# A change to a kernel

A Trainium2 kernel in raw Bass. Each change is traced through the code before it is run; then its result is given, and at the end why.

## The inputs

From the reference program:

~~~python
kernel_name = 'mk_macaron_d1_jaxref_r8_c410d8'
_drawn_inputs = setup_inputs
def setup_inputs(seed: int=0):
    np.random.seed(seed)
    _w = jnp.asarray
    def _L0_attn_setup():
        import jax, jax.numpy as jnp
        import numpy as np
        D_MODEL = 256
        GN_EPS = 1e-05
        key = jax.random.key(seed)
        ks = jax.random.split(key, 6)
        B, T, D = (4, 256, D_MODEL)
        s = 1.0 / np.sqrt(D)
        return {'x': jax.random.normal(ks[0], (B, T, D), dtype=jnp.float32), 'Wr': jax.random.normal(ks[1], (D, D), dtype=jnp.float32) * s, 'Wk': jax.random.normal(ks[2], (D, D), dtype=jnp.float32) * s, 'Wv': jax.random.normal(ks[3], (D, D), dtype=jnp.float32) * s, 'Wo': jax.random.normal(ks[4], (D, D), dtype=jnp.float32) * s, 'decay': jnp.ones((D,), dtype=jnp.float32) * 0.99, 'gn_weight': jnp.ones((D,), dtype=jnp.float32), 'gn_bias': jnp.zeros((D,), dtype=jnp.float32)}
    _L0_attn_in = _L0_attn_setup()
    def _L0_ffn_setup():
        import jax, jax.numpy as jnp
        import numpy as np
        from jax import lax
        B, S, H = (1, 256, 256)
        E, I, TOP_K = (64, 64, 8)
        SHARED_I = 64
        key = jax.random.key(seed)
        ks = jax.random.split(key, 8)
        sc = 0.02
        return {'hidden_states': jax.random.normal(ks[0], (B, S, H), jnp.float32), 'router_w': jax.random.normal(ks[1], (E, H), jnp.float32) * sc, 'gate_up_proj': jax.random.normal(ks[2], (E, 2 * I, H), jnp.float32) * sc, 'down_proj': jax.random.normal(ks[3], (E, H, I), jnp.float32) * sc, 'shared_gate_w': jax.random.normal(ks[4], (SHARED_I, H), jnp.float32) * sc, 'shared_up_w': jax.random.normal(ks[5], (SHARED_I, H), jnp.float32) * sc, 'shared_down_w': jax.random.normal(ks[6], (H, SHARED_I), jnp.float32) * sc, 'shared_expert_gate_w': jax.random.normal(ks[7], (1, H), jnp.float32) * sc}
    _L0_ffn_in = _L0_ffn_setup()
    _d = {'L0_attn_x': _L0_attn_in['x'], 'L0_attn_Wr': _L0_attn_in['Wr'], 'L0_attn_Wk': _L0_attn_in['Wk'], 'L0_attn_Wv': _L0_attn_in['Wv'], 'L0_attn_Wo': _L0_attn_in['Wo'], 'L0_attn_decay': _L0_attn_in['decay'], 'L0_attn_gn_weight': _L0_attn_in['gn_weight'], 'L0_attn_gn_bias': _L0_attn_in['gn_bias'], 'L0_ffn_router_w': _L0_ffn_in['router_w'], 'L0_ffn_gate_up_proj': _L0_ffn_in['gate_up_proj'], 'L0_ffn_down_proj': _L0_ffn_in['down_proj'], 'L0_ffn_shared_gate_w': _L0_ffn_in['shared_gate_w'], 'L0_ffn_shared_up_w': _L0_ffn_in['shared_up_w'], 'L0_ffn_shared_down_w': _L0_ffn_in['shared_down_w'], 'L0_ffn_shared_expert_gate_w': _L0_ffn_in['shared_expert_gate_w']}
    _x0 = _d['L0_attn_x']
    _d['L0_attn_x'] = jax.random.normal(jax.random.fold_in(jax.random.key(seed), 1), (4, 1024, 256), dtype=_x0.dtype)
    del _x0
    return _d
def setup_inputs(seed=0):
    import zlib
    import numpy as np
    out = dict(_drawn_inputs(seed))
    spreads = {'L0_attn_decay': (0.9900000095367432, 0.2),
     'L0_attn_gn_weight': (1.0, 0.2),
     'L0_attn_gn_bias': (0.0, 0.1)}
    factors = {'L0_ffn_router_w': 8.0,
     'L0_ffn_gate_up_proj': 8.0,
     'L0_ffn_down_proj': 8.0,
     'L0_ffn_shared_gate_w': 8.0,
     'L0_ffn_shared_up_w': 8.0,
     'L0_ffn_shared_down_w': 8.0,
     'L0_ffn_shared_expert_gate_w': 8.0}
    for name, (base, spread) in spreads.items():
        noise = np.random.default_rng([zlib.crc32(name.encode()), seed]).standard_normal(out[name].shape)
        drawn = base * np.exp(spread * noise) if base else spread * noise
        out[name] = jnp.asarray(drawn.astype(out[name].dtype))
    for name, factor in factors.items():
        out[name] = (out[name] * factor).astype(out[name].dtype)
    return out
~~~

## The kernel

This version passes the check below. Parts that the changes do not touch are left out, as marked.

~~~python
from contextlib import ExitStack, contextmanager
import concourse.bass as bass
from concourse import mybir
F32 = mybir.dt.float32
F32R = mybir.dt.float32r
ALU = mybir.AluOpType
ACT = mybir.ActivationFunctionType
AX_X = mybir.AxisListType.X
P = 128
D = 256
KC = D // P
B, T = 4, 1024
TILES = T // P
CH = 512
CHUNKS = T // CH
E, I, TOPK = 64, 64, 8
COLS = E + 1
PAIRS = E // 2 + 1
SLOTS = 3
STEPS = PAIRS // SLOTS
PAIR_W = 4 * P + D
QUAD = TILES // CHUNKS
TAIL = STEPS - TILES
BLOCKS = 2 * B
EPS = 1e-5
GOLD = 16
FIRST_PRODUCTS = ((0, 0), (0, 1), (1, 0))
assert PAIRS == STEPS * SLOTS and TAIL == SLOTS
SPLIT_CREDIT = SLOTS
DOWN_CREDIT = 4
WEIGHTED_CREDIT = 2 * SLOTS
HIDDEN_CREDIT = 2
ONE = 1
class Count:
    def __init__(self, start=0):
        self.base, self.off = start, 0
    def at(self, more=0):
        return self.base + (self.off + more) if self.off + more else self.base
    def up(self):
        self.off += 1
        return self.at()
@contextmanager
def counted_loop(eng, times, counts, per):
    before = [(c.base, c.off) for c in counts]
    with eng.Fori(0, times) as i:
        for c, (base, off), k in zip(counts, before, per):
            c.base, c.off = base + i * k + off, 0
        yield i
        for c, k in zip(counts, per):
            assert c.off == k, (c.off, k)
    for c, (base, off), k in zip(counts, before, per):
        c.base, c.off = base, off + times * k
def build(nc, x, w_pairs, w_router, w_attn, decay, gn, eye, pos, out):
    with ExitStack() as ctx:
        def sb(name, shape, dt=F32):
            return ctx.enter_context(nc.sbuf_tensor(name, shape, dt))
        def bank(name):
            return ctx.enter_context(nc.psum_tensor(name, [P, CH], F32))
        def sem(name):
            return ctx.enter_context(nc.semaphore(name))
        X = sb("X", [P, B * TILES, D])
# ... lines 62 to 67 left out
        hid = sb("hid", [P, 2, CH])
        hi_h = sb("hi_h", [P, 2, CH], F32R)
# ... lines 70 to 101 left out
        r_s = sb("r_s", [P, CH])
        k_s = sb("k_s", [P, CH])
        carry = sb("carry", [P, KC])
        state = sb("state", [P, KC, T])
        half_scale = sb("half_scale", [P, KC, T])
        inv = sb("inv", [P, KC, T])
        hi_n = sb("hi_n", [P, KC, CH], F32R)
        lo_n = sb("lo_n", [P, KC, CH], F32R)
        ones = sb("ones", [P, 1])
        mean_w = sb("mean_w", [P, P])
        par = sb("par", [P, 3, KC])
        bn24 = sb("bn24", [P, 4, 6])
        gstat = sb("gstat", [P, 8])
        aff = sb("aff", [P, 2, KC])
        O = [[bank(f"O{m}{c}") for c in range(CHUNKS)] for m in range(KC)]
        G, U, S0, S1 = bank("G"), bank("U"), bank("S0"), bank("S1")
        comb_d = nc.dram_tensor("comb_scratch", (2, COLS, T), F32).ap()
        raw_a = state[:, :, :].rearrange("p k t -> p (k t)")
        pos_b = ffn_o[:, 0, :]
        first_z = state[:, :, :].rearrange("p k t -> p (k t)").rearrange("p (t c) -> p t c", c=D)
        first_zt = ffn_o
        first_banks = [G, U, O[0][0], O[0][1]]
        x_in = [sem(f"x_in{b}") for b in range(B)]
        consts_in = [sem(f"consts_in{i}") for i in range(6)]
        w_in = [sem(f"w_in{i}") for i in range(SLOTS)]
        weight_in = [sem(f"weight_in{i}") for i in range(SLOTS)]
        w_hi, w_split = sem("w_hi"), sem("w_split")
        gate_done, up_done, down_done = sem("gate_done"), sem("up_done"), sem("down_done")
        silu_done, gated, weighted, hid_hi, hidden = (sem(n) for n in ("silu_done", "gated", "weighted", "hid_hi", "hidden"))
        out_done = sem("out_done")
        s0_full, s0_used, s1_full, s1_used = (sem(n) for n in ("s0_full", "s0_used", "s1_full", "s1_used"))
        first_full, first_zt_done, first_low = sem("first_full"), sem("first_zt_done"), sem("first_low")
        mean_done = sem("mean_done")
        var_done, rstd_done, z_done, z_hi = sem("var_done"), sem("rstd_done"), sem("z_done"), sem("z_hi")
        ex_in, ex_done, comb_done, comb_out = (sem(n) for n in ("ex_in", "ex_done", "comb_done", "comb_out"))
        dve_link, act_link = sem("dve_link"), sem("act_link")
        mem_set, exponent_set = sem("mem_set"), sem("exponent_set")
        var_a_done, rstd_a_done, za_done, za_hi = sem("var_a_done"), sem("rstd_a_done"), sem("za_done"), sem("za_hi")
        k_scaled = sem("k_scaled")
        part_done, spread_done, group_rstd, affine, normed, n_split = (
            sem(n) for n in ("part_done", "spread_done", "group_rstd", "affine", "normed", "n_split"))
        a_hi, a_lo, table_done, table_in, decay_done = sem("a_hi"), sem("a_lo"), sem("table_done"), sem("table_in"), sem("decay_done")
        stored, last_stored = sem("stored"), sem("last_stored")
        F_AT = {False: (0, 1, 2, 3), True: (0, 2, 5, 7)}
        L_AT = {False: (0, 1, 2, 3), True: (0, 3, 6, 9)}
        A_AT = ((0, 1), (1, 1), (1, 2), (0, 3))
        K_AT, V_AT, R_AT = (4, 6), (4, 7), (5, 8)
        QUAD_USES = {False: (4, 4), True: (8, 10)}
        COMB_AT = {False: (0, 0), True: (0, 2)}
        MEAN_AT, VAR_AT = 0, 1
        WO_AT = (1, 3)
        OUT_AT = {False: (1, 1), True: (3, 5)}
        USES = {a: tuple(CHUNKS * QUAD_USES[a][i] + OUT_AT[a][i] + CHUNKS for i in range(2)) for a in (False, True)}
        TABLE_PARTS = 8
        UNITS = 2 * SLOTS
        FIRST = (ONE + 2, ONE + 2)
        def walk(eng, block, counts=(), quiet=(), busy=()):
            at = FIRST
            block(0, 0, at, True, False)
            at = tuple(x + y for x, y in zip(at, USES[False]))
            with counted_loop(eng, B, list(counts), list(busy)) as b:
                block(b + 1, (b + 1) % B, tuple(x + b * y for x, y in zip(at, USES[True])), True, True)
            at = tuple(x + B * y for x, y in zip(at, USES[True]))
            with counted_loop(eng, 2, list(counts), list(quiet)) as b:
                block(b + B + 1, b + 1, tuple(x + b * y for x, y in zip(at, USES[False])), True, False)
            at = tuple(x + 2 * y for x, y in zip(at, USES[False]))
            block(BLOCKS - 1, B - 1, at, False, False)
# ... lines 169 to 171 left out
        def _(sp):
            def load_w(pair, n, p):
                sp.wait_ge(w_split, n + 1)
                sp.dma_start(raw_w[:, p, :], w_pairs[pair]).then_inc(w_in[p], GOLD)
            def step(k, j, seam=False, final=False):
                s = k * STEPS + j
                for p in range(SLOTS):
                    n = s * SLOTS + p
                    if not (seam and p > 0):
                        load_w(j * SLOTS + p + 2, n + 2, (p + 2) % SLOTS)
                    elif not final:
                        load_w(p - 1, n + 2, p - 1)
                    if p == 0 and isinstance(j, int) and j == 0:
                        sp.wait_ge(comb_out, GOLD * (k + 1))
                    sp.wait_ge(weighted, 2 * n + 2)
                    for half in range(2):
                        e = E if (seam and p == SLOTS - 1) else (j * SLOTS + p) * 2 + half
                        sp.dma_start(weight_b[half * I:(half + 1) * I, p, :],
                                     comb_d[bass.ds(k % 2, 1), bass.ds(e, 1), :]
                                     .rearrange("o e t -> (o e) t").to_broadcast([I, T])).then_inc(weight_in[p], GOLD)
            def block(k, fb, at, prep, attn):
                step(k, 0)
                with sp.Fori(1, STEPS - 1) as j:
                    step(k, j)
                step(k, STEPS - 1, True, not prep)
            sp.dma_start(X[:, 0:TILES, :], x[0].rearrange("(t p) c -> p t c", p=P)).then_inc(x_in[0], GOLD)
            sp.dma_start(par[:, 0, :], decay).then_inc(consts_in[4], GOLD)
            sp.dma_start(pos_b, pos.to_broadcast([P, T])).then_inc(consts_in[3], GOLD)
            sp.dma_start(ident[:], eye).then_inc(consts_in[0], GOLD)
            sp.dma_start(router[:], w_router).then_inc(consts_in[1], GOLD)
            load_w(0, 0, 0)
            load_w(1, 1, 1)
            sp.dma_start(par[:, 1:3, :], gn).then_inc(consts_in[5], GOLD)
            for b in range(1, B):
                sp.dma_start(X[:, b * TILES:(b + 1) * TILES, :],
                             x[b].rearrange("(t p) c -> p t c", p=P)).then_inc(x_in[b], GOLD)
            sp.wait_ge(first_full, len(first_banks))
            sp.dma_start(raw_a, w_attn).then_inc(consts_in[2], GOLD)
            walk(sp, block)
            end = tuple(f + 4 * a + 3 * n for f, a, n in zip(FIRST, USES[True], USES[False]))
            for c in range(CHUNKS):
                for g, used in enumerate((s0_used, s1_used)):
                    sp.wait_ge(used, end[g] + c + 1)
                    t = c * QUAD + g * 2
                    sp.dma_start(out[B - 1, t * P:(t + 2) * P, :].rearrange("(t p) c -> p t c", p=P),
                                 X[:, (B - 1) * TILES + t:(B - 1) * TILES + t + 2, :]).then_inc(last_stored, GOLD)
            sp.wait_ge(last_stored, 2 * CHUNKS * GOLD)
        @block_ctx.gpsimd
        def _(pool):
# ... lines 221 to 228 left out
            def split_lo(s, p):
                n = s * SLOTS + p
                pool.wait_ge(w_hi, n + 1)
                pool.tensor_tensor(lo_w[:, p, :], raw_w[:, p, :], hi_w[:, p, :].bitcast(F32),
                                   ALU.subtract).then_inc(w_split, 1)
            def rstd_of(j, n, tiles):
                pool.wait_ge(var_done, tiles)
                pool.tensor_tensor(rstd[:, bass.ds(j, n)], ve[:, bass.ds(j, n)], mhalf[:, 0:n], ALU.pow).then_inc(rstd_done, 1)
            def attend(k, at, c, q):
                batch = k - 1
                if q < QUAD:
                    pool.wait_ge(var_a_done, batch * TILES + c * QUAD + q + 1)
                    pool.tensor_tensor(rstd_a[:, q:q + 1], ve_a[:, q:q + 1], mhalf[:, 0:1], ALU.pow).then_inc(rstd_a_done, 1)
                if q in (6, 8):
                    m = (6, 8).index(q)
                    pool.wait_ge(s0_used, at[0] + K_AT[m] + 1)
                    pool.wait_ge(table_done, KC * TABLE_PARTS)
                    pool.tensor_tensor(k_s[:], k_s[:], inv[:, m, bass.ds(c * CH, CH)], ALU.mult).then_inc(k_scaled, 1)
            def block(k, fb, at, prep, attn):
                s = k * STEPS
                if prep:
# ... lines 250 to 264 left out
                for i in range(TAIL):
                    for p in range(SLOTS):
                        if prep or (i, p) < (TAIL - 1, 1):
                            split_lo(s + TILES + i + (p + 2) // SLOTS, (p + 2) % SLOTS)
                        if attn and (i, p) == (0, 2):
                            pool.wait_ge(s1_used, at[1] + CHUNKS * QUAD_USES[True][1] + VAR_AT + 1)
                            pool.tensor_tensor(gstat[:, 6:7], gstat[:, 5:6], mhalf[:, 0:1], ALU.pow).then_inc(group_rstd, 1)
            def store(b, at):
                pool.wait_ge(s0_used, at[0])
                pool.wait_ge(s1_used, at[1])
                pool.dma_start(out[bass.ds(b, 1), :, :].rearrange("o (t p) c -> p (o t) c", p=P),
                               X[:, bass.ds(b * TILES, TILES), :]).then_inc(stored, GOLD)
            rstd_of(0, TILES, TILES)
            split_lo(0, 0)
            split_lo(0, 1)
            walk(pool, block)
            pool.wait_ge(stored, (B - 1) * GOLD)
        @block_ctx.scalar
        def _(act):
            def split_hi(s, p):
                n = s * SLOTS + p
                act.wait_ge(w_in[p], GOLD * (s + 1))
                act.wait_ge(down_done, 2 * n)
                nc.scalar.activation(hi_w[:, p, :], raw_w[:, p, :], ACT.Copy).then_inc(w_hi, 1)
            def silu(s, p, c, shared=False):
                u = s * UNITS + 2 * p + c
                act.wait_ge(gate_done, u + 1)
                act.wait_ge(hidden, u + HIDDEN_CREDIT - 1)
                src, dst = (slice(0, I), slice(I, P)) if shared else (slice(0, P), slice(0, P))
                nc.scalar.activation(hid[dst, c, :], G[src, :], ACT.Silu).then_inc(silu_done, 1)
            def high_z(zp, j, s0_at):
                act.wait_ge(s0_full, s0_at + 1)
                nc.scalar.activation(hi_z[:, zp, :, bass.ds(j * P, P)],
                                     S0[:, 0:D].rearrange("p (k t) -> p k t", k=KC), ACT.Copy).then_inc(z_hi, 1)
            def exps(k):
                act.wait_ge(ex_in, 2 * k + 2)
                nc.scalar.activation(ex[:], ex[:], ACT.Exp).then_inc(ex_done, 1)
            def store_comb(k, s0_at, s1_at):
                act.wait_ge(s0_used, s0_at + 1)
                act.wait_ge(s1_used, s1_at + 1)
                act.dma_start(comb_d[bass.ds(k % 2, 1)].rearrange("o e t -> (o e) t"), comb_t[:]).then_inc(comb_out, GOLD)
            def out_copy(k, c, s1_before):
                act.wait_ge(down_done, DOWN_CREDIT + 2 * PAIRS * (k + 1) - (1 - c))
                act.wait_ge(s1_full, s1_before)
                for m in range(KC):
                    nc.scalar.activation(ffn_o[:, m, c * CH:(c + 1) * CH], O[m][c][:], ACT.Copy, scale=0.5).then_inc(out_done, 1)
            def attend(k, at, c, q):
                batch = k - 1
# ... lines 313 to 327 left out
            def normalise_batch(c):
                for m in range(KC):
                    nc.scalar.activation(state[:, m, c * CH:(c + 1) * CH], state[:, m, c * CH:(c + 1) * CH], ACT.Identity,
                                         bias=aff[:, 1, m:m + 1], scale=aff[:, 0, m:m + 1]).then_inc(normed, 1)
            def attention_hi(w):
                act.wait_ge(consts_in[2], GOLD)
                nc.scalar.activation(hi_a[:, bass.ds(w, 1)].rearrange("p w k n -> p (w k n)"),
                                     raw_a[:, bass.ds(w * KC * D, KC * D)], ACT.Copy).then_inc(a_hi, 1)
            def pair(s, i, p, mid=None, shared=False):
                split_hi(s + (p + 2) // SLOTS, (p + 2) % SLOTS)
                nxt = (s + (p + 1) // SLOTS, (p + 1) % SLOTS)
                silu(*nxt, 0, shared)
                if mid:
                    mid()
                silu(*nxt, 1, shared)
            def block(k, fb, at, prep, attn):
                s = k * STEPS
                if prep:
# ... lines 346 to 351 left out
                                def mid():
                                    if p == 1:
                                        high_z((k + 1) % 2, c * QUAD + i, atc[0] + F_AT[attn][i])
                                    if attn:
                                        attend(k, atc, c, i * SLOTS + p)
# ... lines 357 to 388 left out
                if prep:
                    silu(s + 1, 0, 1)
            act.wait_ge(consts_in[4], GOLD)
            nc.scalar.activation(par[:, 0, :], par[:, 0, :], ACT.Sigmoid).then_inc(act_link, 1)
            act.wait_ge(decay_done, 1)
            nc.scalar.activation(par[:, 0, :], par[:, 0, :], ACT.Ln).then_inc(act_link, 1)
            act.wait_ge(act_link, 2)
            act.wait_ge(consts_in[3], GOLD)
            for m in range(KC):
                nc.scalar.activation(half_scale[:, m, :], pos_b, ACT.Exp, scale=par[:, 0, m:m + 1]).then_inc(table_in, 1)
# ... lines 399 to 401 left out
            for i, S in enumerate(first_banks):
                act.wait_ge(first_full, i + 1)
                for t in range(2):
                    src = S[:, t * D:(t + 1) * D].rearrange("p (k t) -> p k t", k=KC)
                    tok = slice((2 * i + t) * P, (2 * i + t + 1) * P)
                    nc.scalar.activation(first_zt[:, :, tok], src, ACT.Copy).then_inc(first_zt_done, 1)
                for t in range(2):
                    src = S[:, t * D:(t + 1) * D].rearrange("p (k t) -> p k t", k=KC)
                    tok = slice((2 * i + t) * P, (2 * i + t + 1) * P)
                    nc.scalar.activation(hi_z[:, 0, :, tok], src, ACT.Copy).then_inc(z_hi, 1)
            exps(0)
            silu(0, 0, 0)
# ... lines 414 to 417 left out
        def _(dve):
            link = Count()
            def linked(ins):
                ins.then_inc(dve_link, 1)
                dve.wait_ge(dve_link, link.up())
            def stats(t, mean_to, ve_to, done):
                linked(nc.vector.bn_stats(bn6[:], X[:, bass.ds(t, 1), :].rearrange("p o c -> p (o c)")))
                nc.vector.tensor_copy(relay[:], bn6[:, 0:1])
                linked(nc.vector.bn_aggr(mv[:], bn6[:]))
                nc.vector.tensor_copy(mean_to, mv[:, 0:1]).then_inc(mean_done, 1)
                nc.vector.tensor_scalar(ve_to, mv[:, 1:2], EPS, None, ALU.add).then_inc(done, 1)
            def ffn_stats(t, j):
                stats(t, mean[:, bass.ds(j, 1)], ve[:, bass.ds(j, 1)], var_done)
            def normalise(t, j, rounds, s0_before):
                dve.wait_ge(rstd_done, rounds)
                dve.wait_ge(s0_full, s0_before)
                nc.vector.tensor_scalar(z[:], X[:, bass.ds(t, 1), :].rearrange("p o c -> p (o c)"), mean[:, bass.ds(j, 1)],
                                        rstd[:, bass.ds(j, 1)], ALU.subtract, ALU.mult).then_inc(z_done, 1)
            def low_z(zp, j, tile, s1_before):
                dve.wait_ge(z_hi, tile + 1)
                src = S0[:, 0:D].rearrange("p (k t) -> p k t", k=KC)
                nc.vector.tensor_tensor(lo_z[:, zp, :, bass.ds(j * P, P)], src,
                                        hi_z[:, zp, :, bass.ds(j * P, P)].bitcast(F32), ALU.subtract)
                dve.wait_ge(s1_full, s1_before)
                nc.vector.tensor_copy(zt[:], src).then_inc(s0_used, 1)
            def take_logits(j, s1_at):
                dve.wait_ge(s1_full, s1_at + 1)
                nc.vector.tensor_copy(logit[:, bass.ds(j, 1), :].rearrange("p o e -> p (o e)"),
                                      S1[:, 0:COLS]).then_inc(s1_used, 1)
            def route_in(s1_at):
                dve.wait_ge(s1_used, s1_at)
                linked(nc.vector.tensor_reduce(row_max[:], logit[:, :, 0:E], AX_X, ALU.max))
                nc.vector.tensor_tensor(ex[:, :, 0:E], logit[:, :, 0:E],
                                        row_max[:].rearrange("p (t o) -> p t o", o=1).to_broadcast([P, TILES, E]),
                                        ALU.subtract).then_inc(ex_in, 1)
                nc.vector.tensor_scalar(ex[:, :, E:COLS], logit[:, :, E:COLS], -1.0, None, ALU.mult).then_inc(ex_in, 1)
            def route_out(k, part):
                if part == 0:
# ... lines 456 to 463 left out
                if part == 1:
                    dve.wait_ge(dve_link, link.at())
                    nc.vector.tensor_reduce(tot[:], top[:], AX_X, ALU.add).then_inc(dve_link, 1)
                    link.up()
                if part == 2:
                    for j in range(TILES):
                        nc.vector.match_replace(rest[:, j, :], top[:, j, :], ex[:, j, 0:E], 0.0).then_inc(dve_link, 1)
                        link.up()
                if part == 3:
                    dve.wait_ge(dve_link, link.at())
                    linked(nc.vector.reciprocal(rtot[:], tot[:]))
                    linked(nc.vector.tensor_tensor(comb[:, :, 0:E], ex[:, :, 0:E], rest[:], ALU.subtract))
                    nc.vector.tensor_tensor(comb[:, :, 0:E], comb[:, :, 0:E],
                                            rtot[:].rearrange("p (t o) -> p t o", o=1).to_broadcast([P, TILES, E]),
                                            ALU.mult).then_inc(comb_done, 1)
            def take_comb(k, s0_at, s1_at):
                if not isinstance(k, int) or k > 0:
                    dve.wait_ge(comb_out, GOLD * k)
                for h, (full, used, S, at) in enumerate(((s0_full, s0_used, S0, s0_at), (s1_full, s1_used, S1, s1_at))):
                    dve.wait_ge(full, at + 1)
                    nc.vector.tensor_copy(comb_t[:, h * CH:(h + 1) * CH], S[0:COLS, :]).then_inc(used, 1)
            def unit(s, p, c, shared=False):
                u = s * UNITS + 2 * p + c
                rows = slice(I, P) if shared else slice(0, P)
                h, up, high = hid[rows, c, :], (G if shared else U)[rows, :], hi_h[rows, c, :]
                low = hi_h[0:I, c, :] if shared else lo_h[:, c, :]
                dve.wait_ge(up_done, u + 1)
                dve.wait_ge(silu_done, u + 1)
                nc.vector.tensor_tensor(h, h, up, ALU.mult).then_inc(gated, 1)
                dve.wait_ge(gated, u + 1)
                if c == 0:
                    dve.wait_ge(weight_in[p], 2 * GOLD * (s + 1))
                nc.vector.tensor_tensor(h, h, weight_b[rows, p, c * CH:(c + 1) * CH], ALU.mult).then_inc(weighted, 1)
                dve.wait_ge(weighted, u + 1 + WEIGHTED_CREDIT)
                dve.wait_ge(down_done, u + 3)
                nc.vector.tensor_copy(high, h).then_inc(hid_hi, 1)
                dve.wait_ge(hid_hi, u + 1)
                nc.vector.tensor_tensor(low, h, high.bitcast(F32), ALU.subtract).then_inc(hidden, 1)
            def add_to_x(b, c, at0, at1):
                for g, (full, used, S, at) in enumerate(((s0_full, s0_used, S0, at0), (s1_full, s1_used, S1, at1))):
                    xt = X[:, bass.ds(b * TILES + c * QUAD + g * 2, 2), :]
                    dve.wait_ge(full, at + 1)
                    nc.vector.tensor_tensor(xt, xt, S[:].rearrange("p (t c) -> p t c", t=2), ALU.add).then_inc(used, 1)
            def attend_x(k, at, c, q):
                batch = k - 1
                st = bass.ds(c * CH, CH)
                if q < QUAD:
                    stats(batch * TILES + c * QUAD + q, mean_a[:, q:q + 1], ve_a[:, q:q + 1], var_a_done)
# ... lines 512 to 525 left out
            def attend_y(k, at, c, q):
# ... lines 527 to 544 left out
                if q in (6, 9):
                    m = (6, 9).index(q)
                    dve.wait_ge(k_scaled, (batch * CHUNKS + c) * KC + m + 1)
                    dve.wait_ge(s1_full, at[1] + V_AT[m] + 1)
                    nc.vector.tensor_tensor(state[:, m, bass.ds(c * CH, CH)], k_s[:], S1[:], ALU.mult).then_inc(s1_used, 1)
            def split_n(c, m, k):
                dve.wait_ge(normed, 4 * (k - 1) + 2 * c + m + 1)
                src = state[:, m, c * CH:(c + 1) * CH]
                linked(nc.vector.tensor_copy(hi_n[:, m, :], src))
                nc.vector.tensor_tensor(lo_n[:, m, :], src, hi_n[:, m, :].bitcast(F32), ALU.subtract).then_inc(n_split, 1)
            def attend_tail(k, at, tail, pos):
                batch = k - 1
                if pos == (0, 1):
                    nc.vector.tensor_copy(relay[:], bn24[:, 0, 0:1])
                    nc.vector.bn_aggr(gstat[:, 0:2], bn24[:].rearrange("p a s -> p (a s)")).then_inc(part_done, 1)
                if pos == (1, 1):
                    dve.wait_ge(s1_full, tail[1] + MEAN_AT + 1)
                    nc.vector.tensor_copy(gstat[:, 2:3], S1[:, 0:1]).then_inc(s1_used, 1)
                    dve.wait_ge(s1_used, tail[1] + MEAN_AT + 1)
                    linked(nc.vector.tensor_tensor(gstat[:, 3:4], gstat[:, 0:1], gstat[:, 2:3], ALU.subtract))
                    nc.vector.tensor_scalar(gstat[:, 4:5], gstat[:, 3:4], gstat[:, 3:4], gstat[:, 1:2],
                                            ALU.mult, ALU.add).then_inc(spread_done, 1)
                if pos == (2, 1):
                    dve.wait_ge(s1_full, tail[1] + VAR_AT + 1)
                    nc.vector.tensor_scalar(gstat[:, 5:6], S1[:, 0:1], EPS, None, ALU.add).then_inc(s1_used, 1)
                if pos == (3, 0):
                    dve.wait_ge(group_rstd, k)
                    linked(nc.vector.tensor_scalar(aff[:, 0, :], par[:, 1, :], gstat[:, 6:7], None, ALU.mult))
                    linked(nc.vector.tensor_scalar(gstat[:, 6:8], aff[:, 0, :], gstat[:, 2:3], None, ALU.mult))
                    nc.vector.tensor_tensor(aff[:, 1, :], par[:, 2, :], gstat[:, 6:8], ALU.subtract).then_inc(affine, 1)
                if pos[0] in (4, 6):
                    split_n((pos[0] - 4) // 2, pos[1], k)
                if pos[0] in (5, 7) and pos[1] == 1:
                    c = (pos[0] - 5) // 2
                    add_to_x(batch, c, tail[0] + WO_AT[0] + c, tail[1] + WO_AT[1] + c)
            def block(k, fb, at, prep, attn):
                s = k * STEPS
                nb = (fb + 1) % B if isinstance(k, int) or attn else fb + 1
# ... lines 583 to 642 left out
                add_to_x(fb, 1, out_at[0] + 1, out_at[1] + 1)
                dve.wait_ge(s0_used, out_at[0] + CHUNKS)
                dve.wait_ge(s1_used, out_at[1] + CHUNKS)
            def make_tables(m, part):
                cols = slice(part * (T // TABLE_PARTS), (part + 1) * (T // TABLE_PARTS))
                scale, inverse = (a[:, bass.ds(m, 1), cols].rearrange("p o t -> p (o t)") for a in (half_scale, inv))
                linked(nc.vector.tensor_scalar(inverse, scale, 1e-10, None, ALU.max))
                nc.vector.tensor_copy(relay[:], ones[:])
                linked(nc.vector.reciprocal(inverse, inverse))
                nc.vector.tensor_scalar(scale, scale, 0.5, None, ALU.mult).then_inc(table_done, 1)
            def attention_lo(w):
                dve.wait_ge(a_hi, w + 1)
                nc.vector.tensor_tensor(lo_a[:, bass.ds(w, 1)].rearrange("p w k n -> p (w k n)"),
                                        raw_a[:, bass.ds(w * KC * D, KC * D)],
                                        hi_a[:, bass.ds(w, 1)].rearrange("p w k n -> p (w k n)").bitcast(F32),
                                        ALU.subtract).then_inc(a_lo, 1)
            ROUTE_LINKS = 1 + 5 + 2 * TILES
            CHUNK_LINKS = {False: 2 * QUAD, True: 2 * QUAD + 2 * QUAD + 5 * KC}
            quiet = CHUNKS * CHUNK_LINKS[False] + ROUTE_LINKS
            busy = 1 + CHUNKS * CHUNK_LINKS[True] + ROUTE_LINKS + 1 + 2 + 2 * KC
            nc.vector.memset(ones[:], 1.0).then_inc(mem_set, 1)
            nc.vector.memset(mean_w[:], 1.0 / P).then_inc(mem_set, 1)
            nc.vector.memset(zero_f[:], 0.0).then_inc(mem_set, 1)
            dve.wait_ge(mem_set, 3)
            nc.vector.tensor_copy(zero_w[:], zero_f[:]).then_inc(mem_set, 1)
            dve.wait_ge(act_link, 1)
            nc.vector.tensor_scalar(par[:, 0, :], par[:, 0, :], 1e-7, None, ALU.max).then_inc(decay_done, 1)
            dve.wait_ge(x_in[0], GOLD)
            for j in range(TILES):
                nc.vector.bn_stats(top[:, j, 0:6], X[:, j, :]).then_inc(dve_link, 1)
                link.up()
            dve.wait_ge(dve_link, link.at())
            for j in range(TILES):
                nc.vector.bn_aggr(rest[:, j, 0:2], top[:, j, 0:6]).then_inc(dve_link, 1)
                link.up()
            dve.wait_ge(dve_link, link.at())
            nc.vector.tensor_scalar(ve[:].rearrange("p (t o) -> p t o", o=1), rest[:, :, 1:2], EPS, None,
                                    ALU.add).then_inc(var_done, TILES)
            nc.vector.tensor_copy(mean[:].rearrange("p (t o) -> p t o", o=1), rest[:, :, 0:1]).then_inc(mean_done, 1)
            dve.wait_ge(mean_done, 1)
            dve.wait_ge(rstd_done, 1)
            for j in range(TILES):
                nc.vector.tensor_scalar(first_z[:, j, :], X[:, j, :], mean[:, j:j + 1], rstd[:, j:j + 1],
                                        ALU.subtract, ALU.mult).then_inc(z_done, 1)
            for i, S in enumerate(first_banks):
                dve.wait_ge(z_hi, 2 * i + 2)
                for t in range(2):
                    tok = slice((2 * i + t) * P, (2 * i + t + 1) * P)
                    nc.vector.tensor_tensor(lo_z[:, 0, :, tok], S[:, t * D:(t + 1) * D].rearrange("p (k t) -> p k t", k=KC),
                                            hi_z[:, 0, :, tok].bitcast(F32), ALU.subtract).then_inc(first_low, 1)
            for h, (full, used, S) in enumerate(((s0_full, s0_used, S0), (s1_full, s1_used, S1))):
                dve.wait_ge(full, ONE + 1)
                nc.vector.tensor_copy(logit[:, h * QUAD:(h + 1) * QUAD, :],
                                      S[:, 0:QUAD * COLS].rearrange("p (t e) -> p t e", e=COLS)).then_inc(used, 1)
            route_in(ONE + 1)
            for part in range(4):
                route_out(0, part)
            take_comb(0, ONE + 1, ONE + 1)
            for b in range(1, B):
                dve.wait_ge(x_in[b], GOLD)
            dve.wait_ge(consts_in[5], GOLD)
            dve.wait_ge(table_in, KC)
            unit(0, 0, 0)
            unit(0, 0, 1)
            walk(dve, block, [link], [quiet], [busy])
        @block_ctx.tensor
        def _(pe):
            hl_w, hl_z, hl_h = (hi_w, lo_w), (hi_z, lo_z), (hi_h, lo_h)
            hl_a, hl_za, hl_n = (hi_a, lo_a), (hi_za, lo_za), (hi_n, lo_n)
            def project(dst, weights, tokens):
                n = 0
                for kc in range(KC):
                    for a, b in FIRST_PRODUCTS:
                        mm = nc.tensor.matmul(dst, weights(a, kc), tokens(b, kc), start=(n == 0), stop=(n == 5))
                        n += 1
                return mm
            def gate_up(s, p, c, zp, shared=False, after_shared=False):
                u = s * UNITS + 2 * p + c
                if c == 0:
                    pe.wait_ge(w_split, s * SLOTS + p + 1 + SPLIT_CREDIT)
                tokens = lambda b, kc: hl_z[b][:, zp, kc, c * CH:(c + 1) * CH]
                pe.wait_ge(silu_done, u)
                if shared or after_shared:
                    pe.wait_ge(gated, u)
                if shared:
                    project(G[:], lambda a, kc: hl_w[a][:, p, kc * P:(kc + 1) * P], tokens).then_inc(gate_done, 1)
                    pe.sem_inc(up_done, 1)
                    return
                project(G[:], lambda a, kc: hl_w[a][:, p, kc * P:(kc + 1) * P], tokens).then_inc(gate_done, 1)
                pe.wait_ge(gated, u)
                project(U[:], lambda a, kc: hl_w[a][:, p, (KC + kc) * P:(KC + kc + 1) * P], tokens).then_inc(up_done, 1)
            def down(s, p, c):
                u = s * UNITS + 2 * p + c
                pe.wait_ge(hidden, u + 1 + HIDDEN_CREDIT)
                for m in range(KC):
                    for a, b in FIRST_PRODUCTS:
                        mm = nc.tensor.matmul(O[m][c][:], hl_w[a][:, p, 4 * P + m * P:4 * P + (m + 1) * P],
                                              hl_h[b][:, c, :], start=False, stop=False)
                mm.then_inc(down_done, 1)
            def down_shared(s, c):
                p = SLOTS - 1
                pe.wait_ge(hidden, s * UNITS + 2 * p + c + 1 + HIDDEN_CREDIT)
                for m in range(KC):
                    cols = slice(4 * P + m * P, 4 * P + (m + 1) * P)
                    nc.tensor.matmul(O[m][c][:], hi_w[:, p, cols], hi_h[:, c, :], start=False, stop=False)
                    mm = nc.tensor.matmul(O[m][c][:], lo_w[I:P, p, cols], hi_h[I:P, c, :], start=False, stop=True)
                mm.then_inc(down_done, 1)
            def clear(c):
                for m in range(KC):
                    nc.tensor.matmul(O[m][c][:], zero_w[:], hi_w[:, 0, 0:CH], start=True, stop=False)
            def transpose_tile(src, S, full, used, done, tile, at):
                pe.wait_ge(done, tile)
                pe.wait_ge(used, at)
                for kc in range(KC):
                    mm = nc.tensor.transpose(S[:, kc * P:(kc + 1) * P], src[:, kc * P:(kc + 1) * P], ident[:])
                mm.then_inc(full, 1)
            def route_logits(s0_at, s1_at):
                pe.wait_ge(s0_used, s0_at + 1)
                pe.wait_ge(s1_used, s1_at)
                for kc in range(KC):
                    mm = nc.tensor.matmul(S1[:, 0:COLS], zt[:, kc, :], router[:, kc, :], start=(kc == 0), stop=(kc == 1))
                mm.then_inc(s1_full, 1)
            def transpose_comb(k, s0_at, s1_at):
                pe.wait_ge(comb_done, k + 1)
                for full, used, S, at, h in ((s0_full, s0_used, S0, s0_at, 0), (s1_full, s1_used, S1, s1_at, 1)):
                    pe.wait_ge(used, at)
                    for t in range(QUAD):
                        mm = nc.tensor.transpose(S[0:COLS, t * P:(t + 1) * P], comb[:, h * QUAD + t, :], ident[:])
                    mm.then_inc(full, 1)
            def transpose_out(k, c, s0_at, s1_at):
                pe.wait_ge(out_done, (2 * k + c + 1) * KC)
                for full, used, S, at, g in ((s0_full, s0_used, S0, s0_at, 0), (s1_full, s1_used, S1, s1_at, 1)):
                    pe.wait_ge(used, at)
                    for t in range(2):
                        tok = c * CH + (g * 2 + t) * P
                        for m in range(KC):
                            mm = nc.tensor.transpose(S[:, t * D + m * P:t * D + (m + 1) * P],
                                                     ffn_o[:, m, tok:tok + P], ident[:])
                    mm.then_inc(full, 1)
            def attend(k, at, c, q):
                batch = k - 1
# ... lines 784 to 788 left out
                for w, at_q, which, uses in ((1, (6, 8), 0, K_AT), (2, (6, 9), 1, V_AT), (0, (7, 10), 1, R_AT)):
                    if q in at_q:
# ... lines 791 to 799 left out
                        project(S[:], lambda a, kc: hl_a[a][:, w, kc, m * P:(m + 1) * P],
                                lambda b, kc: hl_za[b][:, kc, :]).then_inc(full, 1)
            def attend_tail(k, tail, t):
                if t == 1:
                    pe.wait_ge(part_done, k)
                    pe.wait_ge(s1_used, tail[1] + MEAN_AT)
                    nc.tensor.matmul(S1[:, 0:1], mean_w[:], gstat[:, 0:1], start=True, stop=True).then_inc(s1_full, 1)
                if t == 2:
                    pe.wait_ge(spread_done, k)
                    pe.wait_ge(s1_used, tail[1] + VAR_AT)
                    nc.tensor.matmul(S1[:, 0:1], mean_w[:], gstat[:, 4:5], start=True, stop=True).then_inc(s1_full, 1)
                if t in (5, 7):
                    c = (t - 5) // 2
                    pe.wait_ge(n_split, 4 * (k - 1) + 2 * c + 2)
                    for which, (S, full, used) in enumerate(((S0, s0_full, s0_used), (S1, s1_full, s1_used))):
                        pe.wait_ge(used, tail[which] + WO_AT[which] + c)
                        for h in range(2):
                            tok = (2 * which + h) * P
                            mm = project(S[:, h * D:(h + 1) * D], lambda a, kc: hl_n[a][:, kc, tok:tok + P],
                                         lambda b, kc: hl_a[b][:, 3, kc, :])
                        mm.then_inc(full, 1)
            def block(k, fb, at, prep, attn):
                s, zp = k * STEPS, k % 2
# ... lines 823 to 842 left out
                else:
                    with pe.Fori(0, TILES) as j:
                        for p in range(SLOTS):
                            nxt = (s + j + (p + 1) // SLOTS, (p + 1) % SLOTS)
                            for c in range(CHUNKS):
                                down(s + j, p, c)
                                gate_up(*nxt, c, zp)
                    out_at = at
                s = s + TILES
                for t in range(TAIL * SLOTS - 1):
                    i, p = divmod(t, SLOTS)
                    nxt = (s + (t + 1) // SLOTS, (t + 1) % SLOTS)
                    shared = t == TAIL * SLOTS - 2
                    down(s + i, p, 0)
                    gate_up(*nxt, 0, zp, shared)
                    down(s + i, p, 1)
                    if prep and t == 3:
                        transpose_comb(k + 1, tail[0] + COMB_AT[attn][0], tail[1] + COMB_AT[attn][1])
                    if attn:
                        attend_tail(k, tail, t)
                    gate_up(*nxt, 1, zp, shared)
                s = s + TAIL - 1
                for c in range(CHUNKS):
                    down_shared(s, c)
                    if c == 0 and prep:
                        gate_up(s + 1, 0, 0, (k + 1) % 2, after_shared=True)
                for c in range(CHUNKS):
                    transpose_out(k, c, out_at[0] + c, out_at[1] + c)
                    if prep:
                        clear(c)
                        if c == 0:
                            gate_up(s + 1, 0, 1, (k + 1) % 2)
            pe.wait_ge(consts_in[0], GOLD)
            pe.wait_ge(consts_in[1], GOLD)
            for i, S in enumerate(first_banks):
                pe.wait_ge(z_done, 2 * i + 2)
                for t in range(2):
                    for kc in range(KC):
                        mm = nc.tensor.transpose(S[:, t * D + kc * P:t * D + (kc + 1) * P],
                                                 first_z[:, 2 * i + t, kc * P:(kc + 1) * P], ident[:])
                mm.then_inc(first_full, 1)
            for h, (full, S) in enumerate(((s0_full, S0), (s1_full, S1))):
                for t in range(QUAD):
                    j = h * QUAD + t
                    pe.wait_ge(first_zt_done, j + 1)
                    for kc in range(KC):
                        mm = nc.tensor.matmul(S[:, t * COLS:(t + 1) * COLS], first_zt[:, kc, j * P:(j + 1) * P],
                                              router[:, kc, :], start=(kc == 0), stop=(kc == 1))
                mm.then_inc(full, 1)
            pe.wait_ge(first_low, TILES)
            pe.wait_ge(mem_set, 4)
            gate_up(0, 0, 0, 0)
            clear(0)
            clear(1)
# ... lines 897 to 899 left out
_INS = ["x", "w_pairs", "w_router", "w_attn", "decay", "gn", "eye", "pos"]
_OUT = ((4, 1024, 256), "float32")
def kernel(**inputs):
# ... lines 903 to 907 left out
    def f(name):
        return a["L0_ffn_" + name]
# ... lines 910 to 930 left out
    args = [nc.dram_tensor(k, v.shape, _mybir.dt.from_np(v.dtype), kind="ExternalInput").ap() for k, v in arrays.items()]
    args.append(nc.dram_tensor("out_0_dram", _OUT[0], _mybir.dt.from_np(np.dtype(_OUT[1])), kind="ExternalOutput").ap())
# ... lines 933 to 936 left out
~~~

## The check

Each version is built for the chip and then run in the instruction-level simulator with its race detector on. The run must end, and the outputs must be finite and agree with the reference within bounds. A version can fail by a data race, a semaphore race, a deadlock, NaN or inf, wrong values, a read of memory that it has not written, or a refusal by the build. The simulator fills memory that was never written with NaN and refuses most reads of bytes that still belong to an earlier tile.

## Change 1, to the kernel above

~~~diff
--- before.py
+++ after.py
@@ -121,6 +121,7 @@
         first_z = state[:, :, :].rearrange("p k t -> p (k t)").rearrange("p (t c) -> p t c", c=D)
         first_zt = ffn_o
         first_banks = [G, U, O[0][0], O[0][1]]
+        x_half = sem("x_half")
         x_in = [sem(f"x_in{b}") for b in range(B)]
         consts_in = [sem(f"consts_in{i}") for i in range(6)]
         w_in = [sem(f"w_in{i}") for i in range(SLOTS)]
@@ -194,7 +195,9 @@
                 with sp.Fori(1, STEPS - 1) as j:
                     step(k, j)
                 step(k, STEPS - 1, True, not prep)
-            sp.dma_start(X[:, 0:TILES, :], x[0].rearrange("(t p) c -> p t c", p=P)).then_inc(x_in[0], GOLD)
+            for h, done in enumerate((x_half, x_in[0])):
+                sp.dma_start(X[:, h * QUAD:(h + 1) * QUAD, :],
+                             x[0, h * CH:(h + 1) * CH, :].rearrange("(t p) c -> p t c", p=P)).then_inc(done, GOLD)
             sp.dma_start(par[:, 0, :], decay).then_inc(consts_in[4], GOLD)
             sp.dma_start(pos_b, pos.to_broadcast([P, T])).then_inc(consts_in[3], GOLD)
             sp.dma_start(ident[:], eye).then_inc(consts_in[0], GOLD)
@@ -291,7 +294,7 @@
                 act.wait_ge(gate_done, u + 1)
                 act.wait_ge(hidden, u + HIDDEN_CREDIT - 1)
                 src, dst = (slice(0, I), slice(I, P)) if shared else (slice(0, P), slice(0, P))
-                nc.scalar.activation(hid[dst, c, :], G[src, :], ACT.Silu).then_inc(silu_done, 1)
+                nc.scalar.activation(hid[dst, c, :], (U if shared and c else G)[src, :], ACT.Silu).then_inc(silu_done, 1)
             def high_z(zp, j, s0_at):
                 act.wait_ge(s0_full, s0_at + 1)
                 nc.scalar.activation(hi_z[:, zp, :, bass.ds(j * P, P)],
@@ -485,7 +488,7 @@
             def unit(s, p, c, shared=False):
                 u = s * UNITS + 2 * p + c
                 rows = slice(I, P) if shared else slice(0, P)
-                h, up, high = hid[rows, c, :], (G if shared else U)[rows, :], hi_h[rows, c, :]
+                h, up, high = hid[rows, c, :], (G if shared and c == 0 else U)[rows, :], hi_h[rows, c, :]
                 low = hi_h[0:I, c, :] if shared else lo_h[:, c, :]
                 dve.wait_ge(up_done, u + 1)
                 dve.wait_ge(silu_done, u + 1)
@@ -667,8 +670,9 @@
             nc.vector.tensor_copy(zero_w[:], zero_f[:]).then_inc(mem_set, 1)
             dve.wait_ge(act_link, 1)
             nc.vector.tensor_scalar(par[:, 0, :], par[:, 0, :], 1e-7, None, ALU.max).then_inc(decay_done, 1)
-            dve.wait_ge(x_in[0], GOLD)
             for j in range(TILES):
+                if j in (0, QUAD):
+                    dve.wait_ge(x_in[0] if j else x_half, GOLD)
                 nc.vector.bn_stats(top[:, j, 0:6], X[:, j, :]).then_inc(dve_link, 1)
                 link.up()
             dve.wait_ge(dve_link, link.at())
@@ -709,26 +713,33 @@
         def _(pe):
             hl_w, hl_z, hl_h = (hi_w, lo_w), (hi_z, lo_z), (hi_h, lo_h)
             hl_a, hl_za, hl_n = (hi_a, lo_a), (hi_za, lo_za), (hi_n, lo_n)
-            def project(dst, weights, tokens):
+            def project(dst, weights, tokens, before_last=None):
                 n = 0
                 for kc in range(KC):
                     for a, b in FIRST_PRODUCTS:
                         mm = nc.tensor.matmul(dst, weights(a, kc), tokens(b, kc), start=(n == 0), stop=(n == 5))
                         n += 1
+                        if n == 5 and before_last is not None:
+                            mm.then_inc(before_last, 1)
                 return mm
             def gate_up(s, p, c, zp, shared=False, after_shared=False):
                 u = s * UNITS + 2 * p + c
                 if c == 0:
                     pe.wait_ge(w_split, s * SLOTS + p + 1 + SPLIT_CREDIT)
                 tokens = lambda b, kc: hl_z[b][:, zp, kc, c * CH:(c + 1) * CH]
-                pe.wait_ge(silu_done, u)
-                if shared or after_shared:
-                    pe.wait_ge(gated, u)
+                gate = lambda a, kc: hl_w[a][:, p, kc * P:(kc + 1) * P]
                 if shared:
-                    project(G[:], lambda a, kc: hl_w[a][:, p, kc * P:(kc + 1) * P], tokens).then_inc(gate_done, 1)
-                    pe.sem_inc(up_done, 1)
+                    if c == 0:
+                        pe.wait_ge(silu_done, u)
+                    else:
+                        pe.wait_ge(gated, u - 1)
+                    project((G, U)[c][:], gate, tokens, up_done).then_inc(gate_done, 1)
                     return
-                project(G[:], lambda a, kc: hl_w[a][:, p, kc * P:(kc + 1) * P], tokens).then_inc(gate_done, 1)
+                if after_shared:
+                    pe.wait_ge(gated, u - 1)
+                else:
+                    pe.wait_ge(silu_done, u)
+                project(G[:], gate, tokens).then_inc(gate_done, 1)
                 pe.wait_ge(gated, u)
                 project(U[:], lambda a, kc: hl_w[a][:, p, (KC + kc) * P:(KC + kc + 1) * P], tokens).then_inc(up_done, 1)
             def down(s, p, c):
@@ -862,16 +873,19 @@
                         attend_tail(k, tail, t)
                     gate_up(*nxt, 1, zp, shared)
                 s = s + TAIL - 1
-                for c in range(CHUNKS):
-                    down_shared(s, c)
-                    if c == 0 and prep:
-                        gate_up(s + 1, 0, 0, (k + 1) % 2, after_shared=True)
-                for c in range(CHUNKS):
-                    transpose_out(k, c, out_at[0] + c, out_at[1] + c)
-                    if prep:
-                        clear(c)
-                        if c == 0:
-                            gate_up(s + 1, 0, 1, (k + 1) % 2)
+                down_shared(s, 0)
+                if prep:
+                    gate_up(s + 1, 0, 0, (k + 1) % 2, after_shared=True)
+                    down_shared(s, 1)
+                    transpose_out(k, 0, out_at[0], out_at[1])
+                    clear(0)
+                    gate_up(s + 1, 0, 1, (k + 1) % 2)
+                    transpose_out(k, 1, out_at[0] + 1, out_at[1] + 1)
+                    clear(1)
+                else:
+                    transpose_out(k, 0, out_at[0], out_at[1])
+                    down_shared(s, 1)
+                    transpose_out(k, 1, out_at[0] + 1, out_at[1] + 1)
             pe.wait_ge(consts_in[0], GOLD)
             pe.wait_ge(consts_in[1], GOLD)
             for i, S in enumerate(first_banks):
~~~

### Trace

1. The hunks in diff order.
 - A new semaphore `x_half`.
 - SP: the one load of `X[:, 0:TILES, :]` becomes two of four tiles each, incrementing `x_half` and `x_in[0]`.
 - ACT `silu`: the shared pair with c = 1 reads bank U, no longer G.
 - DVE `unit`: the same unit takes its up half from U.
 - DVE start: `x_half` is waited at j = 0 and `x_in[0]` at j = 4.
 - PE `project`: an optional increment on the fifth matmul.
 - PE `gate_up`: the shared unit writes `(G, U)[c]`, its `up_done` increment moves from a `sem_inc` onto a matmul, and the waits on `silu_done` and `gated` change.
 - PE block end: the loops are unrolled. Without `prep`, `transpose_out` 0 goes before `down_shared(s, 1)`.

2. The load split. h = 0 takes `x[0, 0:512, :]` into tiles 0 to 3, and h = 1 takes rows 512 to 1023 into tiles 4 to 7. With `(t p) c` and p = 128, t is 4 on both sides. Together they cover the old destination without overlap. Each DMA has its own semaphore and a wait for 16. By the Trainium skill's page on DMA, only the full 16 means that all data landed, and sharing a semaphore between two DMAs in flight is the hazard; it is absent here.

3. Can any reader reach tiles 0 to 3 having seen only `x_in[0]`? DVE waits `x_half` before `bn_stats` of tile 0 and `x_in[0]` before tile 4. All later printed X accesses on DVE follow both. The Pool store follows `s0_used` and `s1_used`, which DVE increments after these waits. The SP store at the end waits on the same pair. No printed line of ACT or PE reads X. Lines 221 to 228 and 399 to 401 are not shown and are not judged.

4. Shared unit numbering. Let a be the shared unit with c = 0; in block 0, s = 10, p = 2, so a = 64, and c = 1 is 65. The unit before, 63, is an ordinary c = 1 unit; the first unit of the next block is 66. In block 1 these are 130, 131, 129 and 132, and in the last block 526 and 527.

5. The G write of unit 64. The wait is `silu_done` >= 64, so the silus of units 0 to 63 are done. Is dropping `gated` >= 64 dangerous? The DVE multiply of unit 63 reads U, not G, since it is not shared. The last reader of G is silu 63. G is free.

6. The U write of unit 65. The wait is `gated, u - 1` = 64, so multiplies 0 to 63 are complete. The last reader of U is multiply 63 (count 64). Unit 64 reads only G on both engines. Hence neither bytes nor bank are shared with a live reader. PE has also passed `down(s + i, p, 1)` of unit 63 just before, which waits for `hidden` >= 63 + 1 + 2, so this wait cannot block for long or for ever.

7. The readers of unit 65. ACT waits `gate_done` >= 66; that increment sits on the sixth matmul, `project(...).then_inc(gate_done, 1)`. It reads `U[0:I]` into `hid[I:P, 1]`. DVE waits `silu_done` >= 66 before reading `U[64:128]`. Both sides take U for the shared unit with c = 1. The weight columns kc*P to (kc+1)*P are unchanged, so rows 0 to 63 are gate and 64 to 127 are up in either bank. Each DVE multiply still has a single PSUM input.

8. `up_done` now rises at the fifth matmul, before the product is finished. Can DVE read a partial sum? `unit` needs both `up_done` >= u + 1 and `silu_done` >= u + 1. Silu u starts only after `gate_done` >= u + 1, which comes with the sixth matmul. The chain sixth matmul, ACT, DVE orders the read. In `project`, n becomes 5 after the fifth matmul, so the two increments sit on different instructions. Unit 64 gives one `up_done` and one `gate_done`; unit 65 likewise. Totals stay 66 per block.

9. Is the order of increments on `up_done` settled? All come from PE matmuls, and the skill's TensorE page says that matmuls start and complete in program order. The replaced `sem_inc` was the only increment of a different kind. No second engine raises it in the printed lines.

10. Reuse after the shared pair. `gate_up(s + 1, 0, 0, ..., after_shared=True)` has u = 66. For G it waits `gated` >= 65: multiply 64 done, and that itself followed silu 64. Silu 65 may still run, but on U. For U it then waits `gated` >= 66: multiply 65 done, which followed silu 65. Both banks are free at their writes. The following unit 67 waits `silu_done` >= 67 for G, whose last reader is silu 66, and `gated` >= 67 for U, whose last reader is multiply 66.

11. Can G receive unit 66 while ACT is about to read unit 64? No: silu 64 precedes multiply 64. ACT silu 66 waits `gate_done` >= 67 and `hidden` >= 67. With a credit of 2 that is 65 completed units, so unit 64 is through with `hid[:, 0]`. That part is untouched.

12. Cycle check at the seam. PE waits for multiply 65. It needs silu 65, which needs `gate_done` 66 (already issued) and `hidden` >= 66, meaning unit 63 finished. DVE unit 64 finishes its copy with `down_done` >= 67: with four credits, downs through unit 62, issued long before. Multiply 65 follows on DVE, and PE is free again. Then `down_shared(s, 1)` needs unit 65's `hidden`, which needs `down_done` >= 68, downs through unit 63. No cycle.

13. Block end with `prep`. Old sequence: shared down 0, gate-up of 66, shared down 1, transpose 0, clear 0, gate-up of 67, transpose 1, clear 1. The unrolled text issues exactly this, with `out_at[0] + 1` and `out_at[1] + 1` for c = 1.

14. Block end without `prep`, k = 7. Transpose 0 now precedes shared down 1. It waits `out_done` >= 15 * 2 = 30. ACT `out_copy(7, 0)` waits `down_done` >= 4 + 66 * 8 - 1 = 531, which shared down 0 (unit 526) supplies: 4 + 527. The later down is not needed. Its second wait, `s1_full, s1_before`, has a call site that is not shown; PE issues nothing less on S1 by this point than before, since shared down never raises `s1_full`.

15. Could ACT or DVE need shared down 1 before serving transpose 0? DVE unit 527 needs `down_done` >= 530, downs through unit 525. In the old order DVE had to finish unit 527 before any output transpose could exist, so its add of chunk 0 comes later in its program. The hidden ACT statements between silu and `out_copy` are not guessed at; among printed waits on `down_done`, `split_hi` concerns weights of later pairs, which this block does not have. ACT reads `O[m][0]` while PE writes `O[m][1]`: different banks. `out_copy(7, 1)` waits for 532, all downs.

16. Weighing. No printed line yields a fault. The riskiest new access is the write of U for the shared c = 1 unit, together with G being rewritten before silu 65 ends. It is closed by `pe.wait_ge(gated, u - 1)` in both places, because multiply 63 is the last reader of U and multiply 64 the last reader of G. What remains is hidden call sites in ACT's last block. The version is expected to pass.

Verdict before the run: it passes the check (chance of passing: 91 in 100).

### Result

The version passed the check.

## Why change 1 passed

A near version failed with a semaphore race:

~~~text
SemaphoreRace: DVE (I-4383) waits for semaphore $120 up_done >= 64, which can be met by PE (I-8497) (incremented it to 64) and also by PE (I-8513) (incremented it to 65): on hardware the wait may pass after either.
~~~

From that version to this one:

~~~diff
--- before.py
+++ after.py
@@ -714,5 +714,5 @@
             hl_w, hl_z, hl_h = (hi_w, lo_w), (hi_z, lo_z), (hi_h, lo_h)
             hl_a, hl_za, hl_n = (hi_a, lo_a), (hi_za, lo_za), (hi_n, lo_n)
-            def project(dst, weights, tokens):
+            def project(dst, weights, tokens, before_last=None):
                 n = 0
                 for kc in range(KC):
@@ -720,4 +720,6 @@
                         mm = nc.tensor.matmul(dst, weights(a, kc), tokens(b, kc), start=(n == 0), stop=(n == 5))
                         n += 1
+                        if n == 5 and before_last is not None:
+                            mm.then_inc(before_last, 1)
                 return mm
             def gate_up(s, p, c, zp, shared=False, after_shared=False):
@@ -732,6 +734,5 @@
                     else:
                         pe.wait_ge(gated, u - 1)
-                    project((G, U)[c][:], gate, tokens).then_inc(gate_done, 1)
-                    pe.sem_inc(up_done, 1)
+                    project((G, U)[c][:], gate, tokens, up_done).then_inc(gate_done, 1)
                     return
                 if after_shared:
~~~

The easiest place to break is `up_done` at the shared pair. The shared unit has only one product, so its `up_done` increment has to come from somewhere else.

In block 0 the shared units are 64 and 65. The near version kept `pe.sem_inc(up_done, 1)` but, for c = 0, of `silu_done` and `gated` waited only for `silu_done` >= 64. Nothing then held that increment back until DVE had passed its unit 63 wait, `up_done` >= 64. The message gives exactly this: the wait can be met by I-8497 (to 64) or I-8513 (to 65). These are likely the last U matmul of unit 63 and the `sem_inc` of unit 64.

The rule broken is in the message: one wait, two increments that can meet it. The Trainium skill's PSUM page gives the mechanism: a sequencer instruction waits only for dispatch of earlier matmuls, not for their completion.

The kernel before the change had the same `sem_inc`, but `pe.wait_ge(gated, u)` preceded it. Multiply 63, and so DVE's wait, was over by then.

Here `mm.then_inc(before_last, 1)` puts the increment on the fifth matmul. By the skill's TensorE page matmuls complete in program order, so it always follows unit 63's. Coming before the product's end is harmless, since `dve.wait_ge(silu_done, u + 1)` depends on `gate_done` from the sixth matmul.

The trace in hindsight. The forecast was right. Step 9 decided it, with step 8 closing the early increment: all `up_done` increments now sit on PE matmuls, which finish in order. Step 9 noted that the old `sem_inc` was of a different kind, but did not connect this to the dropped `gated` >= 64 wait. Step 16 ranked the G and U bank reuse above it, although that reuse is closed by the waits quoted there.

Steps 3, 14 and 15 left lines not shown unjudged: Pool and ACT start-up lines, the `out_copy` call site and ACT's last block. The pass settles for the simulator that none of them brings a race or a deadlock. It settles nothing about the chip.

To carry over. When a wait is removed ahead of a `sem_inc` on PE, check whether that wait also kept the increment from meeting another engine's earlier wait; an increment attached to a matmul keeps its place after earlier matmuls' increments, while a sequencer increment does not.
